# A change to a kernel

A Trainium2 kernel in Tile for eight cores. Each change is traced through the code before it is run; then its result is given, and at the end why.

## The inputs

From the reference program:

~~~python
kernel_name = 'mk_adaln_d1_jaxref_r4_9dfe2f'
~~~

The reference program's inputs, by name, type and shape, before any split over the cores:

~~~text
L0_attn_x: bfloat16 [4, 512, 512]
L0_attn_wq_down: bfloat16 [512, 192]
L0_attn_wq_up: bfloat16 [192, 2048]
L0_attn_wq_rope: bfloat16 [192, 1024]
L0_attn_wkv_down: bfloat16 [512, 128]
L0_attn_wk_up: bfloat16 [128, 2048]
L0_attn_wv_up: bfloat16 [128, 2048]
L0_attn_wk_rope: bfloat16 [512, 64]
L0_attn_wo: bfloat16 [2048, 512]
L0_ffn_router_w: bfloat16 [16, 512]
L0_ffn_w_gate: bfloat16 [16, 512, 352]
L0_ffn_w_up: bfloat16 [16, 512, 352]
L0_ffn_w_down: bfloat16 [16, 352, 512]
L0_ffn_sh_gate: bfloat16 [512, 1408]
L0_ffn_sh_up: bfloat16 [512, 1408]
L0_ffn_sh_down: bfloat16 [1408, 512]
L0_ffn_sh_gate_w: bfloat16 [512, 1]
L0_c: bfloat16 [4, 512]
L0_wmod: bfloat16 [512, 3072]
~~~

## The kernel

This version passes the check below.

~~~python
import numpy as np
import ml_dtypes
import concourse.bass as bass
import concourse.tile as tile
from concourse import mybir
from concourse.libnrt import CoreAddress, get_dma_mask_from_physical
from concourse.replica_groups import logical_to_physical_core_id
BF = mybir.dt.bfloat16
F32 = mybir.dt.float32
ACT = mybir.ActivationFunctionType
ALU = mybir.AluOpType
AX = mybir.AxisListType
NH, HD, RD, QR, KVR = 16, 128, 64, 192, 128
E, IM, ISH = 16, 352, 1408
EPS = 1e-5
ASCALE = 1.0 / float(np.sqrt(HD + RD))
def input_shard_spec():
    return {
        "L0_attn_x": (("core_a", "core_b"), None, None),
        "L0_c": (("core_a", "core_b"), None),
    }
def _slot_tiles(par):
    return [par, 1 - par, 3 - par, 2 + par]
def _tables():
    inv = 1.0 / 10000.0 ** (np.arange(0, RD, 2, dtype=np.float32) / RD)
    out = np.zeros((2, 128, 1792), np.float32)
    for par in range(2):
        tiles = _slot_tiles(par)
        pos = np.concatenate([np.arange(128) + 128 * t for t in tiles])
        fr = np.outer(inv, pos.astype(np.float32))
        out[par, :, 0:512] = np.tile(np.cos(fr), (4, 1))
        out[par, :, 512:1024] = np.tile(np.sin(fr), (4, 1))
        q0 = np.arange(128) + 128 * tiles[0]
        q1 = np.arange(128) + 128 * tiles[2]
        out[par, :, 1024:1280] = np.where(pos[None, :256] > q0[:, None], -1e30, 0.0)
        out[par, :, 1280:1792] = np.where(pos[None, :] > q1[:, None], -1e30, 0.0)
    return out.astype(ml_dtypes.bfloat16)
NCST = 610
def _consts():
    a = np.zeros((128, NCST), np.float32)
    a[:, 0:128] = np.eye(128)
    a[:, 128:256] = np.triu(np.ones((128, 128)))
    a[:, 256:384] = 1.0
    a[:, 384:480] = np.arange(96)[None, :]
    a[:, 480:482] = np.arange(128)[:, None] + np.array([0, 128])[None, :]
    a[:, 482:610] = 4.0 * (np.arange(128)[:, None] == np.arange(128)[None, :] % 16)
    return a.astype(ml_dtypes.bfloat16)
CAP = 96
UPW = 2848
NB = 10
def kernel(tc, ins, outs):
    nc = tc.nc
    PE = mybir.EngineType.PE
    x_d = ins["L0_attn_x"]
    out_d = outs[0]
    pid = nc.sync.partition_id()
    par = pid % 2
    cst_d = nc.inline_tensor(_consts(), name="cst_c")
    tab_d = nc.inline_tensor(_tables(), name="tab_c")
    def pool(name, bufs=1, side="left"):
        return tc.alloc_tile_pool(name=name, bufs=bufs, side=side)
    cp = pool("const")
    shp = pool("shw")
    srl = pool("shr")
    atp = pool("attn")
    rot = pool("rot", bufs=2)
    stp = pool("start", side="right")
    srot = pool("srot", bufs=2, side="right")
    mm = nc.tensor.matmul
    ps = tc.alloc_tile_pool(name="ps", bufs=1, space=bass.MemoryType.PSUM)
    TAGS = {"S0": 1, "S1": 1, "S2": 1, "S3": 1, "pt": 2, "pol": 1, "pso": 1}
    def bank(tag, name, shape=(128, 512), dt=F32):
        return ps.tile(list(shape), dt, name=name, tag=tag, bufs=TAGS[tag])
    turn = [0]
    def any_bank(shape, dt, name):
        turn[0] += 1
        return bank(("S0", "S1", "pt", "S2", "S3", "pt")[turn[0] % 6], name, shape, dt)
    cst = cp.tile([128, NCST], BF, name="cst")
    ident, triu, ones, iota = cst[:, 0:128], cst[:, 128:256], cst[:, 256:384], cst[:, 384:480]
    tokid, rep16 = cst[:, 480:482], cst[0:16, 482:610]
    c_sb = stp.tile([128, 4], BF, name="c_sb")
    x_sb = cp.tile([128, 4, 512], BF, name="x_sb")
    masks = atp.tile([128, 768], BF, name="masks")
    tabs = stp.tile([128, 1024], BF, name="tabs")
    wm = stp.tile([128, 4, 1024], BF, name="wm")
    wm2 = atp.tile([128, 4, 2048], BF, name="wm2")
    wmv = ins["L0_wmod"].rearrange("(p k) n -> p k n", k=4)
    nc.scalar.dma_start(c_sb[:], ins["L0_c"][0, :].rearrange("(p k) -> p k", k=4))
    nc.scalar.dma_start(wm[:, 0, :], wmv[:, 0, 0:1024])
    offs = [par * 128, (1 - par) * 128, (3 - par) * 128, (2 + par) * 128]
    for s in range(4):
        nc.sync.dma_start(x_sb[:, s, :], x_d[0, bass.ds(offs[s], 128), :])
    nc.sync.dma_start(cst[:], cst_d[:, :])
    nc.sync.dma_start(wm[:, 1:4, :], wmv[:, 1:4, 0:1024])
    wkvd = stp.tile([128, 4, 128], BF, name="wkvd")
    nc.sync.dma_start(wkvd[:], ins["L0_attn_wkv_down"].rearrange("(p k) n -> p k n", k=4))
    wkr = stp.tile([128, 4, 64], BF, name="wkr")
    nc.sync.dma_start(wkr[:], ins["L0_attn_wk_rope"].rearrange("(p k) n -> p k n", k=4))
    wqd0 = stp.tile([128, 4, 192], BF, name="wqd0")
    nc.sync.dma_start(wqd0[:], ins["L0_attn_wq_down"].rearrange("(p k) n -> p k n", k=4))
    wku = stp.tile([128, 2048], BF, name="wku")
    nc.sync.dma_start(wku[:], ins["L0_attn_wk_up"][:, :])
    wqu1 = stp.tile([128, 2048], BF, name="wqu1")
    wqu2 = stp.tile([128, 2048], BF, name="wqu2")
    def load_wqu(c):
        nc.sync.dma_start(wqu1[:, c], ins["L0_attn_wq_up"][0:128, c])
        nc.sync.dma_start(wqu2[0:64, c], ins["L0_attn_wq_up"][128:192, c])
        nc.sync.dma_start(wqu2[64:128, c], ins["L0_attn_wq_up"][128:192, c])
    load_wqu(slice(0, 512))
    nc.sync.dma_start(tabs[:], tab_d[bass.ds(par, 1), :, 0:1024].rearrange("o p n -> (o p) n"))
    wqr1 = stp.tile([128, 1024], BF, name="wqr1")
    wqr2 = stp.tile([128, 1024], BF, name="wqr2")
    nc.sync.dma_start(wqr1[:], ins["L0_attn_wq_rope"][0:128, :])
    nc.sync.dma_start(wqr2[0:64, :], ins["L0_attn_wq_rope"][128:192, :])
    nc.sync.dma_start(wqr2[64:128, :], ins["L0_attn_wq_rope"][128:192, :])
    nc.sync.dma_start(masks[:], tab_d[bass.ds(par, 1), :, 1024:1792].rearrange("o p n -> (o p) n"))
    load_wqu(slice(512, 2048))
    nc.sync.dma_start(wm2[:], wmv[:, :, 1024:3072])
    rw = cp.tile([16, 512], BF, name="rw")
    nc.sync.dma_start(rw[:], ins["L0_ffn_router_w"][:, :])
    tokf = cp.tile([128, 2], F32, name="tokf")
    nc.gpsimd.tensor_copy(tokf[:], tokid)
    sgw = cp.tile([128, 4], BF, name="sgw")
    nc.sync.dma_start(sgw[:], ins["L0_ffn_sh_gate_w"].rearrange("(p k) o -> p (k o)", k=4))
    wvu = atp.tile([128, 2048], BF, name="wvu")
    nc.sync.dma_start(wvu[:], ins["L0_attn_wv_up"][:, :])
    wo = atp.tile([128, 16, 512], BF, name="wo")
    nc.sync.dma_start(wo[:], ins["L0_attn_wo"].rearrange("(h p) n -> p h n", p=128))
    shg = shp.tile([128, 2 * UPW], BF, name="shg", tag="sh0", bufs=1)[:, 0:5632].rearrange("p (k n) -> p k n", k=4)
    shu = shp.tile([128, 2 * UPW], BF, name="shu", tag="sh1", bufs=1)[:, 0:5632].rearrange("p (k n) -> p k n", k=4)
    shd = shp.tile([128, 2 * UPW], BF, name="shd", tag="sh2", bufs=1)[:, 0:5632].rearrange("p (j n) -> p j n", j=11)
    nc.sync.dma_start(shg, ins["L0_ffn_sh_gate"].rearrange("(p k) n -> p k n", k=4))
    nc.sync.dma_start(shu, ins["L0_ffn_sh_up"].rearrange("(p k) n -> p k n", k=4))
    nc.sync.dma_start(shd, ins["L0_ffn_sh_down"].rearrange("(j p) n -> p j n", p=128))
    modT = cp.tile([128, 4, 4], F32, name="modT")
    ga_b = atp.tile([128, 512], F32, name="ga_b")
    gb_b = cp.tile([128, 512], F32, name="gb_b")
    x1 = cp.tile([128, 2, 512], F32, name="x1")
    h2n = cp.tile([128, 2, 512], BF, name="h2n")
    h2T = cp.tile([128, 256, 4], BF, name="h2T")
    st = cp.tile([128, 6, 6], F32, name="st")
    mv = cp.tile([128, 6, 2], F32, name="mv")
    rstd = cp.tile([128, 6], F32, name="rstd")
    mhalf = cp.tile([128, 4], F32, name="mhalf")
    nc.gpsimd.memset(mhalf[:], -0.5)
    warm = cp.tile([128, 1], F32, name="warm")
    nc.gpsimd.memset(warm[:], 1.0)
    nc.gpsimd.tensor_tensor(out=warm[:], in0=warm[:], in1=mhalf[:, 0:1], op=ALU.pow)
    ash = cp.tile([128, 11, 256], BF, name="ash")
    rwT = cp.tile([128, 4, 17], BF, name="rwT")
    scb = cp.tile([128, 4, 128], BF, name="scb")
    sc = cp.tile([128, 4], BF, name="sc")
    def ln_rstd(i0, n):
        r = rstd[:, i0:i0 + n]
        nc.gpsimd.tensor_scalar(out=r, in0=mv[:, i0:i0 + n, 1], scalar1=EPS, scalar2=1.0, op0=ALU.add, op1=ALU.mult)
        nc.gpsimd.tensor_tensor(out=r, in0=r, in1=mhalf[:, 0:n], op=ALU.pow)
    core_order = tc.manual_schedule(engines={PE, mybir.EngineType.DVE, mybir.EngineType.Activation, mybir.EngineType.Pool})
    core_order.__enter__()
    wup = stp.tile([128, 512], BF, name="wup")
    nc.vector.memset(wup[:], 0.0)
    pwu = bank("pt", "pwu")
    def keep_warm(n):
        for i in range(n):
            mm(pwu[:], wup[:, 0:128], wup[:], start=True, stop=True)
    keep_warm(25)
    scf = stp.tile([128, 4], F32, name="scf")
    xn = stp.tile([128, 4, 512], BF, name="xn")
    hT = stp.tile([128, 4, 512], BF, name="hT")
    epsc = stp.tile([128, 1], F32, name="epsc")
    nc.vector.memset(epsc[:], EPS)
    nc.scalar.activation(scf[:], c_sb[:], ACT.Exp, scale=-1.0)
    nc.vector.tensor_scalar(out=scf[:], in0=scf[:], scalar1=1.0, scalar2=None, op0=ALU.add)
    nc.vector.reciprocal(scf[:], scf[:])
    nc.vector.tensor_tensor(out=sc[:], in0=c_sb[:], in1=scf[:], op=ALU.mult)
    for s in range(4):
        nc.vector.bn_stats(st[:, s, :], x_sb[:, s, :])
        nc.vector.bn_aggr(mv[:, s, :], st[:, s, :])
    std = stp.tile([128, 4], F32, name="std")
    nc.scalar.activation(std[:], mv[:, 0:4, 1], ACT.Sqrt, bias=epsc[:, 0:1], scale=1.0)
    nc.scalar.activation(scf[:], scf[:], ACT.Exp)
    nc.vector.reciprocal(rstd[:, 0:4], std[:])
    for s in range(4):
        nc.vector.tensor_scalar(out=xn[:, s, :], in0=x_sb[:, s, :], scalar1=mv[:, s, 0:1], scalar2=rstd[:, s:s + 1], op0=ALU.subtract, op1=ALU.mult)
    xnv = xn[:].rearrange("p s (h f) -> p s f h", f=4)
    def mod_cols(w, first, tag="pol", later=False):
        psm = bank(tag, "psm", (128, 8))
        wk = w.rearrange("p k (m h f) -> p k m f h", m=2, f=4)
        for mi in range(2):
            for f in range(4):
                for k in range(4):
                    mm(psm[:, mi * 4 + f:mi * 4 + f + 1], wk[:, k, mi, f, :], sc[:, k:k + 1], start=(k == 0), stop=(k == 3))
        def put():
            nc.vector.tensor_copy(modT[:, first, :], psm[:, 0:4])
            nc.vector.tensor_scalar(out=modT[:, first + 1, :], in0=psm[:, 4:8], scalar1=1.0, scalar2=None, op0=ALU.add)
        return put if later else put()
    pst = [bank(f"S{f}", "pst", (128, 512), BF) for f in range(4)]
    for s in range(4):
        for f in range(4):
            nc.tensor.transpose(pst[f][:, s * 128:(s + 1) * 128], xnv[:, s, f, :], ident)
        if s == 1:
            mod_cols(wm[:], 0)
    keep_warm(4)
    for f in range(4):
        if f % 2 == 0:
            nc.vector.tensor_scalar(out=hT[:, f, :], in0=pst[f][:], scalar1=modT[:, 1, f:f + 1], scalar2=modT[:, 0, f:f + 1], op0=ALU.mult, op1=ALU.add)
        else:
            nc.scalar.activation(hT[:, f, :], pst[f][:], ACT.Identity, bias=modT[:, 0, f:f + 1], scale=modT[:, 1, f:f + 1])
    wkrA = stp.tile([128, 4, 2, 4, 32], BF, name="wkrA")
    wqd = stp.tile([128, 4, 128], BF, name="wqd")
    for j in range(2):
        nc.gpsimd.tensor_copy(wqd[:, :, j * 64:(j + 1) * 64], wqd0[:, :, 128:192])
    for j in range(4):
        nc.gpsimd.tensor_copy(wkrA[:, :, :, j, :], wkr[:].rearrange("p k (two d) -> p k two d", two=2))
    cosT = tabs[:, 0:512]
    sinT = tabs[:, 512:1024]
    csq = stp.tile([128, 2, 2, 256], BF, name="csq")
    for ab in range(2):
        nc.gpsimd.tensor_copy(csq[:, 0, ab, :].rearrange("p (s t) -> p s t", s=2), cosT.rearrange("p (s t) -> p s t", s=4)[:, 0::2, :])
        nc.gpsimd.tensor_copy(csq[:, 1, ab, :].rearrange("p (s t) -> p s t", s=2), sinT.rearrange("p (s t) -> p s t", s=4)[:, 0::2, :])
    w1v = stp.tile([128, 4, 2, 128], BF, name="w1v")
    w2v = stp.tile([128, 4, 128], BF, name="w2v")
    for ab in range(2):
        nc.gpsimd.tensor_copy(w1v[:, :, ab, :].rearrange("p g (j d) -> p g j d", d=32),
                              wqr1[:].rearrange("p (g j two d) -> p two g j d", g=4, j=4, two=2)[:, ab, :, :, :])
    for ab in range(2):
        r = slice(64 * ab, 64 * ab + 64)
        nc.gpsimd.tensor_copy(w2v[r, :, :].rearrange("p g (j d) -> p g j d", d=32),
                              wqr2[r, :].rearrange("p (g j two d) -> p two g j d", g=4, j=4, two=2)[:, ab, :, :, :])
    for k in range(4):
        nc.gpsimd.tensor_copy(scb[:, k, :], sc[:, k:k + 1].to_broadcast([128, 128]))
    kvT = atp.tile([128, 512], BF, name="kvT")
    psk = bank("pso", "psk")
    for f in range(4):
        mm(psk[:], wkvd[:, f, :], hT[:, f, :], start=(f == 0), stop=(f == 3))
    nc.scalar.copy(kvT[:], psk[:])
    ql1 = stp.tile([128, 256], BF, name="ql1")
    ql2 = stp.tile([128, 256], BF, name="ql2")
    hown = hT[:].rearrange("p f (s t) -> p f s t", s=4)
    psq = bank("pol", "psq")
    for f in range(4):
        mm(psq[:, 0:256], wqd0[:, f, 0:128], hown[:, f, 0::2, :], start=(f == 0), stop=(f == 3))
    for f in range(4):
        mm(psq[:, 256:512], wqd[:, f, :], hown[:, f, 0::2, :], start=(f == 0), stop=(f == 3))
    nc.scalar.copy(ql1[:], psq[:, 0:256])
    nc.vector.tensor_copy(ql2[:], psq[:, 256:512])
    kr = atp.tile([128, 2, 512], BF, name="kr")
    kps = []
    def k_rope(ab):
        p = bank(f"S{ab}", "psr")
        for f in range(4):
            mm(p[:], wkrA[:, f, ab, :, :].rearrange("p a b -> p (a b)"), hT[:, f, :], start=(f == 0), stop=(f == 3))
        kps.append(p)
    wkT = stp.tile([128, 16, 128], BF, name="wkT")
    def wk_trans(g):
        pw = bank("pt", "pw", (128, 512), BF)
        for j in range(4):
            h = 4 * g + j
            nc.tensor.transpose(pw[:, j * 128:(j + 1) * 128], wku[:, h * 128:(h + 1) * 128], ident)
        o = wkT[:, 4 * g:4 * g + 4, :].rearrange("p a b -> p (a b)")
        if g >= 2:
            nc.scalar.copy(o, pw[:])
        else:
            nc.vector.tensor_copy(o, pw[:])
    qr = atp.tile([128, 4, 2, 256], BF, name="qr")
    qabs = atp.tile([128, 16, 256], BF, name="qabs")
    def q_rope(gp, tags):
        pr = [bank(tags[ab], "pr") for ab in range(2)]
        for i in range(2):
            for ab in range(2):
                mm(pr[ab][:, i * 256:(i + 1) * 256], w1v[:, 2 * gp + i, ab, :], ql1[:], start=(i == 0), stop=False, skip_group_check=True)
        for i in range(2):
            for ab in range(2):
                r = slice(64 * ab, 64 * ab + 64)
                mm(pr[ab][:, i * 256:(i + 1) * 256], w2v[r, 2 * gp + i, :], ql2[r, :], start=False, stop=True, skip_group_check=True, tile_position=(64 * ab, 0))
        qraw[gp] = rope_raw(pr)
    qraw = {}
    def rope_raw(pr, raw=None, abs_=(0, 1)):
        if raw is None:
            raw = srot.tile([128, 2, 512], BF, name="raw", bufs=3)
        for ab in abs_:
            nc.scalar.copy(raw[:, ab, :], pr[ab][:])
        return raw
    def rope_mul(eng, raw, tq, tab, c, ab):
        n = c.stop - c.start
        for cs in range(2):
            eng.tensor_tensor(out=tq[:, 2 * ab + cs, 0:n], in0=raw[:, ab, c], in1=tab[cs][:, 0:n], op=ALU.mult)
    def rope_sum(eng, tq, o0, o1, n):
        eng.tensor_tensor(out=o0, in0=tq[:, 0, 0:n], in1=tq[:, 3, 0:n], op=ALU.subtract)
        eng.tensor_tensor(out=o1, in0=tq[:, 2, 0:n], in1=tq[:, 1, 0:n], op=ALU.add)
    bg = []
    def bg_run(n):
        for _ in range(min(n, len(bg))):
            bg.pop(0)()
    def q_turn_bg(g):
        c = slice(256 * (g % 2), 256 * (g % 2) + 256)
        raw = qraw[g // 2]
        tq = srot.tile([128, 4, 256], BF, name="tqq")
        for ab in range(2):
            for cs in range(2):
                bg.append(lambda ab=ab, cs=cs: nc.gpsimd.tensor_tensor(out=tq[:, 2 * ab + cs, :], in0=raw[:, ab, c], in1=csq[:, cs, 0, :], op=ALU.mult))
        bg.append(lambda: nc.gpsimd.tensor_tensor(out=qr[:, g, 0, :], in0=tq[:, 0, :], in1=tq[:, 3, :], op=ALU.subtract))
        bg.append(lambda: nc.gpsimd.tensor_tensor(out=qr[:, g, 1, :], in0=tq[:, 2, :], in1=tq[:, 1, :], op=ALU.add))
    def q_turn(g, eng):
        c = slice(256 * (g % 2), 256 * (g % 2) + 256)
        tq = srot.tile([128, 4, 256], BF, name="tqq")
        for ab in range(2):
            rope_mul(eng, qraw[g // 2], tq, [csq[:, cs, 0, :] for cs in range(2)], c, ab)
        rope_sum(eng, tq, qr[:, g, 0, :], qr[:, g, 1, :], 256)
    qcs = {}
    def q_content(g, tags):
        pq = [bank(tags[b], "pq") for b in range(2)]
        for j in range(4):
            h = 4 * g + j
            mm(pq[j % 2][:, (j // 2) * 256:(j // 2 + 1) * 256], wqu1[:, h * 128:(h + 1) * 128], ql1[:], start=(j < 2), stop=False, skip_group_check=True)
        for j in range(4):
            h = 4 * g + j
            r = slice(64 * (j % 2), 64 * (j % 2) + 64)
            mm(pq[j % 2][:, (j // 2) * 256:(j // 2 + 1) * 256], wqu2[r, h * 128:(h + 1) * 128], ql2[r, :], start=False, stop=True, skip_group_check=True, tile_position=(64 * (j % 2), 0))
        qc = srot.tile([128, 2, 512], BF, name="qc")
        nc.scalar.copy(qc[:, 0, :], pq[0][:])
        nc.vector.tensor_copy(qc[:, 1, :], pq[1][:])
        qcs[g] = qc
    def q_absorb(g, tags):
        for b in range(2):
            pq2 = bank(tags[b], "pq2")
            for i in range(2):
                mm(pq2[:, i * 256:(i + 1) * 256], wkT[:, 4 * g + 2 * i + b, :], qcs[g][:, b, i * 256:(i + 1) * 256], start=True, stop=True)
            o = qabs[:, 4 * g + b:4 * g + b + 3:2, :]
            i_ = pq2[:].rearrange("p (i t) -> p i t", i=2)
            if b == 0 or g < 2:
                nc.scalar.copy(o, i_)
            else:
                nc.vector.tensor_copy(o, i_)
    kvt = atp.tile([128, 4, 128], BF, name="kvt")
    def kv_trans():
        pst2 = bank("pt", "pst2", (128, 512), BF)
        for s in range(4):
            nc.tensor.transpose(pst2[:, s * 128:(s + 1) * 128], kvT[:, s * 128:(s + 1) * 128], ident)
        nc.vector.tensor_copy(kvt[:].rearrange("p a b -> p (a b)"), pst2[:])
    wk_trans(0)
    kv_trans()
    k_rope(0)
    kraw = rope_raw(kps, None, (0,))
    ktq = xn
    rope_mul(nc.vector, kraw, ktq, [cosT, sinT], slice(0, 512), 0)
    wk_trans(1)
    k_rope(1)
    rope_raw(kps, kraw, (1,))
    q_content(0, ("S2", "S3"))
    rope_mul(nc.vector, kraw, ktq, [cosT, sinT], slice(0, 512), 1)
    q_rope(0, ("S0", "S1"))
    rope_sum(nc.vector, ktq, kr[:, 0, :], kr[:, 1, :], 512)
    q_absorb(0, ("pol", "pso"))
    wk_trans(2)
    q_turn(0, nc.vector)
    q_content(1, ("S2", "S3"))
    wk_trans(3)
    ew = {}
    wd = {}
    late = {}
    def load_up(e, t, eng):
        eng.memset(t[:, 2816:2848], 0.0)
        nc.sync.dma_start(t[:, 0:1408].rearrange("p (k n) -> p k n", k=4), ins["L0_ffn_w_gate"][e].rearrange("(p k) n -> p k n", k=4))
        nc.sync.dma_start(t[:, 1408:2816].rearrange("p (k n) -> p k n", k=4), ins["L0_ffn_w_up"][e].rearrange("(p k) n -> p k n", k=4))
        ew[e] = t
    def load_down(e, t):
        v = t.rearrange("p (j n) -> p j n", j=3)
        nc.sync.dma_start(v[:, 0:2, :], ins["L0_ffn_w_down"][e, 0:256, :].rearrange("(j p) n -> p j n", p=128))
        nc.sync.dma_start(v[0:96, 2, :], ins["L0_ffn_w_down"][e, 256:352, :])
        wd[e] = v
    def start_experts():
        late["p"] = pool("expw", side="right")
        for e in range(NB):
            load_up(e, late["p"].tile([128, 2 * 1536], BF, name=f"ew{e}", tag=f"ew{e}", bufs=1)[:], nc.gpsimd)
    groups = [(1, 0), (0, 0), (1, 1), (1, 2), (1, 3), (0, 1), (0, 2), (0, 3)]
    LATE = 1
    NG = len(groups)
    T = {}
    WQ = {0: 256, 1: 512}
    def s_main(i, j):
        if i >= NG:
            return
        qt, g = groups[i]
        W = WQ[qt]
        T["S", i, j] = bank(f"S{j}", "S")
        mm(T["S", i, j][:, 0:W], qabs[:, 4 * g + j, qt * 128:(qt + 1) * 128], kvT[:, 0:W], start=True, stop=False)
    def s_rope(i):
        if i >= NG:
            return
        qt, g = groups[i]
        W = WQ[qt]
        for ab in range(2):
            for j in range(4):
                r = slice(32 * j, 32 * j + 32)
                mm(T["S", i, j][:, 0:W], qr[r, g, ab, qt * 128:(qt + 1) * 128], kr[r, ab, 0:W], start=False, stop=(ab == 1), tile_position=(32 * j, 0))
        T["P", i] = []
        T["D", i] = []
        T["n", i] = rot.tile([128, 4], F32, name="nmax", bufs=3)
        T["r", i] = rot.tile([128, 4], F32, name="rs", bufs=3)
        T["rr", i] = rot.tile([128, 4], F32, name="rr", bufs=3)
    def row_max(i, j):
        qt, g = groups[i]
        W = WQ[qt]
        mask = masks[:, 0:256] if qt == 0 else masks[:, 256:768]
        T["sm", i, j] = rot.tile([128, 512], F32, name="sm", bufs=3)
        nc.vector.tensor_tensor_reduce(out=T["sm", i, j][:, 0:W], in0=T["S", i, j][:, 0:W], in1=mask, scale=-ASCALE, scalar=1e30, op0=ALU.add, op1=ALU.min, accum_out=T["n", i][:, j:j + 1])
    def row_exp(i, j):
        W = WQ[groups[i][0]]
        pr_ = rot.tile([128, 512], BF, name="pr_", bufs=7)
        nc.scalar.activation(pr_[:, 0:W], T["sm", i, j][:, 0:W], ACT.Exp, bias=T["n", i][:, j:j + 1], scale=-1.0, accum_out=T["r", i][:, j:j + 1])
        T["P", i].append(pr_)
    def row_diag(i, j):
        rr = T["rr", i]
        nc.vector.reciprocal(rr[:, j:j + 1], T["r", i][:, j:j + 1])
        dg = rot.tile([128, 128], BF, name="dg", bufs=7)
        nc.gpsimd.tensor_scalar(out=dg[:], in0=ident, scalar1=rr[:, j:j + 1], scalar2=1.0, op0=ALU.mult, op1=ALU.mult)
        T["D", i].append(dg)
        bg_run(2 if j == 2 else 1)
    def p_trans(i, j):
        if not 0 <= i < NG:
            return
        qt, g = groups[i]
        W = WQ[qt]
        nk = W // 128
        if j == 0:
            T["PT", i] = rot.tile([128, 4, 4, 128], BF, name="PT")
        pt = bank("pt", "pt")
        for t in range(nk):
            mm(pt[:, t * 128:(t + 1) * 128], T["P", i][j][:, t * 128:(t + 1) * 128], T["D", i][j][:], start=True, stop=True)
        eng = nc.scalar.copy if j == 2 else nc.vector.tensor_copy
        eng(T["PT", i][:, 0:nk, j, :], pt[:, 0:W].rearrange("p (t q) -> p t q", q=128))
    def av(i):
        qt, g = groups[i]
        nk = WQ[qt] // 128
        pol = bank("pol", "pol")
        for t in range(nk):
            mm(pol[:], kvt[:, t, :], T["PT", i][:, t, :, :].rearrange("p a b -> p (a b)"), start=(t == 0), stop=(t == nk - 1))
        T["pol", i] = pol
    def av_out(i):
        ol = rot.tile([128, 512], BF, name="ol")
        nc.scalar.copy(ol[:], T["pol", i][:])
        T["ol", i] = ol
    def vup(i):
        qt, g = groups[i]
        poh = bank("pol", "poh")
        for j in range(4):
            mm(poh[:, j * 128:(j + 1) * 128], wvu[:, (4 * g + j) * 128:(4 * g + j + 1) * 128], T["ol", i][:, j * 128:(j + 1) * 128], start=True, stop=True)
        oh = ash[:, 9:11, :].rearrange("p a b -> p (a b)") if i == LATE else rot.tile([128, 512], BF, name="oh")[:]
        nc.scalar.copy(oh, poh[:])
        T["oh", i] = oh
    def wout(i, j, late=False):
        if not 0 <= i < NG or (i == LATE and not late):
            return
        qt, g = groups[i]
        if g == 0 and j == 0:
            T["pso"] = bank("pso", "pso")
        mm(T["pso"][:], T["oh", i][:, j * 128:(j + 1) * 128], wo[:, 4 * g + j, :], start=(g == 0 and j == 0), stop=(g == 3 and j == 3))
        if g == 3 and j == 3:
            t1 = rot.tile([128, 512], F32, name="sgn", bufs=1)
            nc.vector.tensor_tensor(out=t1[:], in0=T["pso"][:], in1=ga_b[:], op=ALU.mult)
            T["t1", qt] = t1
    def residual(qt):
        nc.vector.tensor_tensor(out=x1[:, qt, :], in0=T["t1", qt][:], in1=x_sb[:, 2 * qt, :], op=ALU.add)
        nc.vector.bn_stats(st[:, 4 + qt, :], x1[:, qt, :])
        nc.vector.bn_aggr(mv[:, 4 + qt, :], st[:, 4 + qt, :])
        ln_rstd(4 + qt, 1)
    def ln_out(qt):
        nc.vector.tensor_scalar(out=h2n[:, qt, :], in0=x1[:, qt, :], scalar1=mv[:, 4 + qt, 0:1], scalar2=rstd[:, 4 + qt:5 + qt], op0=ALU.subtract, op1=ALU.mult)
    h2v = h2n[:].rearrange("p s (h f) -> p s f h", f=4)
    def h2_trans(s, tags):
        for h in range(2):
            pst = bank(tags[h], "pst3", (128, 2, 128), BF)
            for f in range(2):
                nc.tensor.transpose(pst[:, f, :], h2v[:, s, 2 * h + f, :], ident)
            for f in range(2):
                k = 2 * h + f
                o = h2T[:, s * 128:(s + 1) * 128, k]
                if h == 0:
                    nc.vector.tensor_scalar(out=o, in0=pst[:, f, :], scalar1=modT[:, 3, k:k + 1], scalar2=modT[:, 2, k:k + 1], op0=ALU.mult, op1=ALU.add)
                else:
                    nc.scalar.activation(o, pst[:, f, :], ACT.Identity, bias=modT[:, 2, k:k + 1], scale=modT[:, 3, k:k + 1])
    def gate_raw(off, gt):
        psg = bank("pt", "psg")
        for k in range(4):
            mm(psg[:], scb[:, k, :], wm2[:, k, off:off + 512], start=(k == 0), stop=(k == 3))
        return lambda: nc.scalar.mul(gt[:], psg[:], 2.0)
    def gate_fix(gt, tmp):
        nc.scalar.activation(tmp[:], gt[:], ACT.Abs)
        nc.vector.tensor_scalar(out=gt[:], in0=gt[:], scalar1=0.0, scalar2=0.5, op0=ALU.is_ge, op1=ALU.subtract)
        nc.vector.scalar_tensor_tensor(out=gt[:], in0=tmp[:], scalar=0.5, in1=gt[:], op0=ALU.max, op1=ALU.mult)
    def mod2():
        put = mod_cols(wm2[:, :, 512:1536], 2, "pt", True)
        prw = bank("pt", "prw", (128, 4, 16), BF)
        for f in range(4):
            nc.tensor.transpose(prw[:, f, :], rw[:].rearrange("e (h f) -> e f h", f=4)[:, f, :], ident[0:16, 0:16])
        def out():
            put()
            nc.vector.tensor_copy(rwT[:, :, 0:16], prw[:])
            nc.vector.tensor_copy(rwT[:, :, 16:17], sgw[:].rearrange("p (k o) -> p k o", o=1))
        return out
    def shared_up(s, j):
        pg = any_bank([128, 2, 128], F32, "pgs")
        for w, W in enumerate((shg, shu)):
            for f in range(4):
                mm(pg[:, w, :], W[:, f, j * 128:(j + 1) * 128], h2T[:, s * 128:(s + 1) * 128, f], start=(f == 0), stop=(f == 3))
        sl = srl.tile([128, 128], BF, name="sls", bufs=3)
        nc.scalar.activation(sl[:], pg[:, 0, :], ACT.Silu)
        nc.vector.tensor_tensor(out=ash[:, j, s * 128:(s + 1) * 128], in0=pg[:, 1, :], in1=sl[:], op=ALU.mult)
    for j in range(4):
        s_main(0, j)
    q_absorb(1, ("pol", "pso"))
    s_rope(0)
    q_rope(1, ("pol", "pso"))
    for i in range(NG):
        mid = 2 <= i
        row_max(i, 0)
        row_exp(i, 0)
        if i > 0:
            row_diag(i - 1, 3)
        p_trans(i - 1, 0)
        row_max(i, 1)
        p_trans(i - 1, 1)
        if mid:
            av(i - 2)
            av_out(i - 2)
        if i == 1:
            q_absorb(2, ("pol", "pso"))
        s_main(i + 1, 0)
        row_exp(i, 1)
        p_trans(i - 1, 2)
        s_main(i + 1, 1)
        if i == 2:
            q_absorb(3, ("pso", "pt"))
        row_max(i, 2)
        row_exp(i, 2)
        if i == 0:
            mod2()()
            q_content(2, ("pol", "pso"))
            gates = [gate_raw(0, ga_b)]
        wout(i - 3, 0)
        row_max(i, 3)
        row_diag(i, 0)
        wout(i - 3, 1)
        p_trans(i - 1, 3)
        s_main(i + 1, 2)
        if i == 0:
            gates.append(gate_raw(1536, gb_b))
        if mid:
            vup(i - 2)
        row_diag(i, 1)
        if i == 1:
            q_content(3, ("pol", "pso"))
        wout(i - 3, 2)
        wout(i - 3, 3)
        row_exp(i, 3)
        if i == 0:
            for g in gates:
                g()
        s_main(i + 1, 3)
        s_rope(i + 1)
        row_diag(i, 2)
        if i == 0:
            q_turn(1, nc.vector)
        if i < 2:
            q_turn_bg(2 + i)
        if i == 3:
            bg_run(99)
            srot.release()
            stp.release()
            start_experts()
        if i == 5:
            gate_fix(ga_b, rot.tile([128, 512], F32, name="sgn", bufs=1))
    row_diag(7, 3)
    residual(1)
    ln_out(1)
    core_order.__exit__(None, None, None)
    pe_order = tc.manual_schedule(engines={PE, mybir.EngineType.Pool})
    pe_order.__enter__()
    av(6)
    av_out(6)
    p_trans(7, 0)
    p_trans(7, 1)
    for j in range(4):
        wout(LATE, j, True)
    p_trans(7, 2)
    p_trans(7, 3)
    wout(5, 0)
    wout(5, 1)
    vup(6)
    wout(5, 2)
    wout(5, 3)
    h2_trans(1, ("S0", "S1"))
    av(7)
    av_out(7)
    for j in range(4):
        wout(6, j)
    shared_up(1, 0)
    vup(7)
    shared_up(1, 1)
    for j in range(4):
        wout(7, j)
    residual(0)
    ln_out(0)
    shared_up(1, 2)
    rot.release()
    atp.release()
    fp = pool("ffn")
    fr = pool("ffnr", bufs=2)
    for e in range(0, 9, 3):
        t = fp.tile([128, 3 * 1536], BF, name=f"wd{e}")
        for q in range(3):
            load_down(e + q, t[:, 1536 * q:1536 * (q + 1)])
    lg = fp.tile([128, 2, 17], F32, name="lg")
    m8 = fp.tile([128, 2, 8], F32, name="m8")
    dl = fp.tile([128, 2, 16], F32, name="dl")
    ex = fp.tile([128, 2, 16], F32, name="ex")
    exs = fp.tile([128, 2], F32, name="exs")
    mk = fp.tile([128, 2, 16], BF, name="mk")
    pm = fp.tile([128, 2, 16], F32, name="pm")
    s4 = fp.tile([128, 2], F32, name="s4")
    comb = fp.tile([128, 2, 16], BF, name="comb")
    sg = fp.tile([128, 2], F32, name="sg")
    posm = fp.tile([128, 2, 16], BF, name="posm")
    most = fp.tile([128, 1], mybir.dt.int32, name="most")
    posi = fp.tile([128, 3, 2, 16], mybir.dt.int32, name="posi")
    lo = fp.tile([128, 2, 16, 16], BF, name="lo")
    hi = fp.tile([128, 2, 16, 6], BF, name="hi")
    ix16 = fp.tile([16, 96], BF, name="ix16")
    ix = fp.tile([128, 96], mybir.dt.uint16, name="ix")
    hs = fp.tile([128, 16, 96, 4], BF, name="hs", tag="big", bufs=1)
    Sw = fp.tile([128, 2, 3, 16, 32], BF, name="Sw")
    def route_logits():
        plg = any_bank([128, 2, 17], F32, "plg")
        for s in range(2):
            for f in range(4):
                mm(plg[:, s, :], h2T[:, s * 128:(s + 1) * 128, f], rwT[:, f, :], start=(f == 0), stop=(f == 3))
        nc.vector.tensor_copy(lg[:], plg[:])
        for s in range(2):
            nc.vector.max(m8[:, s, :], lg[:, s, 0:16])
        nc.vector.tensor_tensor(out=mk[:], in0=lg[:, :, 0:16], in1=m8[:, :, 3:4].to_broadcast([128, 2, 16]), op=ALU.is_ge)
        nc.vector.tensor_tensor(out=dl[:], in0=lg[:, :, 0:16], in1=m8[:, :, 0:1].to_broadcast([128, 2, 16]), op=ALU.subtract)
        nc.scalar.activation(dl[:], dl[:], ACT.Tanh, scale=0.5)
    def route_pos():
        pcs = any_bank([128, 2, 16], F32, "pcs")
        mm(pcs[:, 0, :], triu, mk[:, 0, :], start=True, stop=True)
        mm(pcs[:, 1, :], ones, mk[:, 0, :], start=True, stop=False)
        mm(pcs[:, 1, :], triu, mk[:, 1, :], start=False, stop=True)
        nc.vector.tensor_tensor(out=posm[:], in0=pcs[:], in1=mk[:], op=ALU.mult)
        nc.vector.tensor_scalar(out=posi[:, 0, :, :], in0=posm[:], scalar1=-1.0, scalar2=None, op0=ALU.add)
        nc.vector.tensor_scalar(out=posi[:, 1, :, :], in0=posi[:, 0, :, :], scalar1=15, scalar2=None, op0=ALU.bitwise_and)
        nc.vector.tensor_scalar(out=posi[:, 2, :, :], in0=posi[:, 0, :, :], scalar1=4, scalar2=None, op0=ALU.arith_shift_right)
        for o, n, k in ((hi, 6, 2), (lo, 16, 1)):
            io = iota[:, 0:n].rearrange("p (a b r) -> p a b r", a=1, b=1).to_broadcast([128, 2, 16, n])
            pw = posi[:, k, :, :].rearrange("p s (e q) -> p s e q", q=1).to_broadcast([128, 2, 16, n])
            nc.vector.tensor_tensor(out=o[:], in0=io, in1=pw, op=ALU.is_equal)
        for s in range(2):
            nc.vector.tensor_scalar(out=hi[:, s, :, :], in0=hi[:, s, :, :], scalar1=tokf[:, s:s + 1], scalar2=None, op0=ALU.mult)
        nc.vector.tensor_scalar(out=posm[:], in0=posm[:], scalar1=-1.0, scalar2=None, op0=ALU.add)
        nc.vector.reduce_max(most[:], pcs[:, 1, :], axis=AX.X)
    def route_index(part):
        if part == 0:
            pix = any_bank([16, 96], F32, "pix")
            for e in range(E):
                for s in range(2):
                    mm(pix[:, 6 * e:6 * e + 6], lo[:, s, e, :], hi[:, s, e, :], start=(s == 0), stop=(s == 1))
            nc.vector.tensor_copy(ix16[:], pix[:])
        else:
            pix = any_bank([128, 96], F32, "pix2")
            mm(pix[:], rep16, ix16[:], start=True, stop=True)
            nc.vector.tensor_copy(ix[:], pix[:])
    def gather(e):
        nc.gpsimd.indirect_copy(hs[:, e:e + 2, :, :].rearrange("p e r f -> p (e r) f"), h2T[:], ix[:, 6 * e:6 * e + 12], True)
    def route_weights():
        nc.vector.tensor_scalar(out=ex[:], in0=dl[:], scalar1=-1.0, scalar2=1.0, op0=ALU.mult, op1=ALU.add)
        nc.vector.reciprocal(ex[:], ex[:])
        nc.vector.scalar_tensor_tensor(out=ex[:], in0=dl[:], scalar=1.0, in1=ex[:], op0=ALU.add, op1=ALU.mult)
        nc.vector.tensor_tensor(out=pm[:], in0=ex[:], in1=mk[:], op=ALU.mult)
        nc.vector.reduce_sum(exs[:], ex[:], axis=AX.X)
        nc.vector.reduce_sum(s4[:], pm[:], axis=AX.X)
        nc.vector.scalar_tensor_tensor(out=s4[:], in0=exs[:], scalar=1e-9, in1=s4[:], op0=ALU.mult, op1=ALU.max)
        nc.vector.reciprocal(s4[:], s4[:])
        nc.vector.tensor_tensor(out=comb[:], in0=pm[:], in1=s4[:].rearrange("p (s o) -> p s o", o=1).to_broadcast([128, 2, 16]), op=ALU.mult)
        nc.scalar.activation(sg[:], lg[:, :, 16], ACT.Tanh, scale=0.5)
        nc.vector.tensor_scalar(out=sg[:], in0=sg[:], scalar1=1.0, scalar2=0.5, op0=ALU.add, op1=ALU.mult)
    def one_hot(s, i):
        io = iota[:, 32 * i:32 * i + 32].rearrange("p (o r) -> p o r", o=1).to_broadcast([128, 16, 32])
        pw = posm[:, s, :].rearrange("p (e q) -> p e q", q=1).to_broadcast([128, 16, 32])
        cw = comb[:, s, :].rearrange("p (e q) -> p e q", q=1).to_broadcast([128, 16, 32])
        S = fr.tile([128, 16, 32], BF, name="S")
        nc.vector.tensor_tensor(out=S[:], in0=io, in1=pw, op=ALU.is_equal)
        nc.vector.tensor_tensor(out=Sw[:, s, i, :, :], in0=S[:], in1=cw, op=ALU.mult)
    acc = fp.tile([128, 2, 512], F32, name="acc")
    def shared_down(s):
        py = bank(("pol", "pso")[s], "py")
        for j in range(11):
            mm(py[:], ash[:, j, s * 128:(s + 1) * 128], shd[:, j, :], start=(j == 0), stop=(j == 10))
        return py
    def shared_out(s, py):
        nc.vector.scalar_tensor_tensor(out=acc[:, s, :], in0=py[:], scalar=sg[:, s:s + 1], in1=gb_b[:], op0=ALU.mult, op1=ALU.mult)
        nc.vector.tensor_tensor(out=acc[:, s, :], in0=acc[:, s, :], in1=x1[:, s, :], op=ALU.add)
    gate_fix(gb_b, fp.tile([128, 512], F32, name="gtmp"))
    for j in range(3, 11):
        shared_up(1, j)
    py1 = shared_down(1)
    h2_trans(0, ("pt", "pt"))
    route_logits()
    for j in range(11):
        shared_up(0, j)
        if j == 1:
            route_pos()
        if j == 6:
            route_index(0)
        if j == 9:
            route_index(1)
            for e in range(0, E, 2):
                gather(e)
            route_weights()
    for k in range(2):
        t = shp.tile([128, 2 * UPW], BF, name=f"up{k}", tag=f"sh{k}", bufs=1)
        for q in range(2):
            load_up(NB + 2 * k + q, t[:, UPW * q:UPW * (q + 1)], nc.vector)
    py0 = shared_down(0)
    t = shp.tile([128, 2 * UPW], BF, name="up2", tag="sh2", bufs=1)
    for q in range(2):
        load_up(NB + 4 + q, t[:, UPW * q:UPW * (q + 1)], nc.vector)
    shared_out(1, py1)
    shared_out(0, py0)
    STt = fp.tile([128, 12, 2, 128], BF, name="STt")
    def slot_trans(i):
        pstw = any_bank([128, 4, 2, 128], BF, "pstw")
        for qd in range(4):
            for s in range(2):
                nc.tensor.transpose(pstw[:, qd, s, :], Sw[:, s, i, 4 * qd:4 * qd + 4, :].rearrange("p a b -> p (a b)"), ident)
        if i == 1:
            nc.scalar.copy(STt[:, i::3, :, :], pstw[:])
        else:
            nc.vector.tensor_copy(STt[:, i::3, :, :], pstw[:])
    ae = {}
    def overflow():
        ov = fp.tile([128, 8192], BF, name="ov", tag="big", bufs=1)
        ovw = ov[:, 0:2816]
        ovd = ov[:, 2816:4352].rearrange("p (j n) -> p j n", j=3)
        ova = ov[:, 4352:5120].rearrange("p (j n) -> p j n", j=3)
        ovs = ov[:, 5120:5376]
        ovy = fr.tile([128, 512], F32, name="ovy", bufs=1)
        ovc = fr.tile([128, 2, 16], F32, name="ovc", bufs=1)
        with tc.If(n_most > CAP):
            nc.vector.scalar_tensor_tensor(out=ovc[:], in0=posm[:], scalar=CAP - 0.5, in1=comb[:], op0=ALU.is_gt, op1=ALU.mult)
            with tc.For_i(0, E) as e:
                nc.scalar.dma_start(ovw[:, 0:1408].rearrange("p (k n) -> p k n", k=4), ins["L0_ffn_w_gate"][bass.ds(e, 1)].rearrange("o (p k) n -> p (o k) n", k=4))
                nc.scalar.dma_start(ovw[:, 1408:2816].rearrange("p (k n) -> p k n", k=4), ins["L0_ffn_w_up"][bass.ds(e, 1)].rearrange("o (p k) n -> p (o k) n", k=4))
                nc.scalar.dma_start(ovd[:, 0:2, :], ins["L0_ffn_w_down"][bass.ds(e, 1), 0:256, :].rearrange("o (j p) n -> p (o j) n", p=128))
                nc.scalar.dma_start(ovd[0:96, 2, :], ins["L0_ffn_w_down"][bass.ds(e, 1), 256:352, :].rearrange("o p n -> (o p) n"))
                for j in range(3):
                    m = 128 if j < 2 else 96
                    pgu = bank("pol", "pgu", (128, 2, 256))
                    for w in range(2):
                        for f in range(4):
                            c = 1408 * w + f * IM + j * 128
                            mm(pgu[0:m, w, :], ovw[:, c:c + m], h2T[:, :, f], start=(f == 0), stop=(f == 3))
                    nc.scalar.activation(ovs[0:m, :], pgu[0:m, 0, :], ACT.Silu)
                    nc.vector.tensor_tensor(out=ova[0:m, j, :], in0=pgu[0:m, 1, :], in1=ovs[0:m, :], op=ALU.mult)
                for s in range(2):
                    pd = bank("pso", "pd")
                    for j in range(3):
                        k = 128 if j < 2 else 96
                        mm(pd[:], ova[0:k, j, s * 128:(s + 1) * 128], ovd[0:k, j, :], start=(j == 0), stop=(j == 2))
                    nc.vector.scalar_tensor_tensor(out=ovy[:], in0=pd[:], scalar=ovc[:, s, bass.ds(e, 1)], in1=gb_b[:], op0=ALU.mult, op1=ALU.mult)
                    nc.vector.tensor_tensor(out=acc[:, s, :], in0=acc[:, s, :], in1=ovy[:], op=ALU.add)
    def expert_up(e):
        pg = any_bank([128, 3, 96], F32, "pg")
        pu = any_bank([128, 3, 96], F32, "pu")
        for p_, o in ((pg, 0), (pu, 1408)):
            for j in range(3):
                for f in range(4):
                    c = o + f * IM + j * 128
                    mm(p_[:, j, :], ew[e][:, c:c + 128], hs[:, e, :, f], start=(f == 0), stop=(f == 3))
        sl = fr.tile([128, 3, 96], BF, name="sle", bufs=3)
        nc.scalar.activation(sl[:], pg[:], ACT.Silu)
        a = fp.tile([128, 3, 96], BF, name=f"ae{e}")
        nc.vector.tensor_tensor(out=a[:], in0=pu[:], in1=sl[:], op=ALU.mult)
        ae[e] = a
    for e in range(E):
        expert_up(e)
        if e < 4:
            t = late["p"].tile([128, 2 * 1536], BF, name=f"wdx{e}", tag=f"ew{e}", bufs=1)
            for q in range(2):
                if 9 + 2 * e + q < E:
                    load_down(9 + 2 * e + q, t[:, 1536 * q:1536 * (q + 1)])
        if 2 <= e < 8:
            one_hot((e - 2) % 2, (e - 2) // 2)
        if e in (6, 8, 10):
            slot_trans((e - 6) // 2)
    n_most = nc.values_load(most[127:128, 0:1], engines=mybir.ALL_ENGINES, min_val=0, max_val=256)
    overflow()
    every = fp.tile([128, 8, 2, 2, 256], BF, name="every", tag="big", bufs=1)
    for c in range(2):
        for r in range(1, 8):
            nc.gpsimd.memset(every[:, r, c, :, :], 0.0)
    pacc = [bank(("pol", "pso")[s], f"pacc{s}", (128, 2, 256)) for s in range(2)]
    tiles = [(qd, i) for qd in range(4) for i in range(3)]
    ys = {}
    def down(c, n):
        py = any_bank([128, 2, 256], F32, "pyq")
        for u in range(2):
            qd, i = tiles[2 * n + u]
            for j in range(3):
                k = 128 if j < 2 else 96
                for q in range(4):
                    e = 4 * qd + q
                    mm(py[32 * q:32 * q + 32, u, :], ae[e][0:k, j, 32 * i:32 * i + 32], wd[e][0:k, j, c * 256:(c + 1) * 256], start=(j == 0), stop=(j == 2), tile_position=(0, 32 * q))
        y = fr.tile([128, 2, 256], BF, name="y", bufs=8)
        for u in range(2):
            nc.vector.tensor_tensor(out=y[:, u, :], in0=py[:, u, :], in1=gb_b[:, c * 256:(c + 1) * 256], op=ALU.mult)
        ys[n] = y
    def scatter(c, n, s):
        for u in range(2):
            mm(pacc[s][:, c, :], STt[:, 2 * n + u, s, :], ys[n][:, u, :], start=(n == 0 and u == 0), stop=(n == 5 and u == 1))
    def finish(c, s):
        nc.vector.tensor_tensor(out=every[:, 0, c, s, :], in0=pacc[s][:, c, :], in1=acc[:, s, c * 256:(c + 1) * 256], op=ALU.add)
    def send(c, ss, sem):
        w = every[:, :, c, ss, :]
        for arm in tc.SwitchCoreId([mybir.EngineType.Pool], n=128):
            r = arm.logical % 8
            to, ca = peer(arm.logical - r, arm.node_id_4)
            if r != 0:
                cc.remote_dma(w[:, r], w[:, 0], remote_sem=sem, pid=ca.pnc, routing_id=ca.rid,
                              dma_engine_mask=get_dma_mask_from_physical(int(arm) % 128, to))
            else:
                n_in = 0
                for r2 in range(1, 8):
                    fr2 = logical_to_physical_core_id(arm.logical + r2, arm.node_id_4)
                    n_in += bin(get_dma_mask_from_physical(fr2, to)).count("1")
                cc.wait_inc(sem, n_in, acquire=[w[:, 1:8]])
    def store(c, s):
        for pr2 in range(2):
            t = _slot_tiles(pr2)[2 * s]
            eng = nc.sync if pr2 == 0 else nc.scalar
            eng.dma_start(out_d[:, t * 128:(t + 1) * 128, c * 256:(c + 1) * 256].rearrange("b p n -> p b n"), every[:, pr2::2, c, s, :])
    def peer(k, node):
        phys = logical_to_physical_core_id(k, node)
        return phys, CoreAddress.from_physical(phys)
    with tc.collective(replica_groups=[list(range(8))], shared_outs=[every[:]], sems=3) as cc:
        cc.wait_entry_barrier(synchronizes=[every[:, 1:8, :, :, :]])
        for n in range(3):
            down(0, n)
        for n in range(3, 6):
            down(0, n)
        for n in range(6):
            for s in range(2):
                scatter(0, n, s)
        for n in range(3):
            down(1, n)
        for s in range(2):
            finish(0, s)
        send(0, slice(0, 2), cc.sems[0])
        for n in range(3, 6):
            down(1, n)
        for s in range(2):
            for n in range(6):
                scatter(1, n, s)
            finish(1, s)
            send(1, slice(s, s + 1), cc.sems[1 + s])
            if s == 0:
                for s2 in range(2):
                    store(0, s2)
            store(1, s)
    pe_order.__exit__(None, None, None)
    ps.release()
    fr.release()
    fp.release()
    late["p"].release()
    srl.release()
    shp.release()
    cp.release()
~~~

## The check

Each version is built for the chip and then run in the instruction-level simulator with its race detector on. The run must end, and the outputs must be finite and agree with the reference within bounds. A version can fail by a data race, a semaphore race, a deadlock, NaN or inf, wrong values, a read of memory that it has not written, or a refusal by the build. The simulator fills memory that was never written with NaN and refuses most reads of bytes that still belong to an earlier tile. Tile gives a tile its slot at its first write; tiles of one tag take their slots in the order in which the code first writes them, while other ready work may be reordered; a deadlock over slots is found when the kernel is built. The race detector takes semaphore waits and drains, with what follows from them, as order. Queue order serves between TensorE's matmuls and transposes, except in the row-tile case below; on another engine it does not order a compute instruction's write after an earlier compute instruction's read, whatever the distance. It also counts as data races, when nothing orders them, two engines on one PSUM bank and 32-partition quadrant, reads included; two matmuls from different row tiles of one tiling mode into one bank and quadrant; and two Pool instructions in which different Q7 cores both read or both write the same 16 partitions, the cores being counted from each operand's start partition. A wait on an engine's compute instruction covers its earlier compute instructions. Most reads of SBUF or PSUM bytes last written under another tensor's name are refused, padding included.

## Change 1, to the kernel above

~~~diff
--- before.py
+++ after.py
@@ -484,9 +484,10 @@
         for k in range(4):
             mm(psg[:], scb[:, k, :], wm2[:, k, off:off + 512], start=(k == 0), stop=(k == 3))
         return lambda: nc.scalar.mul(gt[:], psg[:], 2.0)
-    def gate_fix(gt, tmp):
+    def gate_sign(gt, tmp):
         nc.scalar.activation(tmp[:], gt[:], ACT.Abs)
         nc.vector.tensor_scalar(out=gt[:], in0=gt[:], scalar1=0.0, scalar2=0.5, op0=ALU.is_ge, op1=ALU.subtract)
+    def gate_mul(gt, tmp):
         nc.vector.scalar_tensor_tensor(out=gt[:], in0=tmp[:], scalar=0.5, in1=gt[:], op0=ALU.max, op1=ALU.mult)
     def mod2():
         put = mod_cols(wm2[:, :, 512:1536], 2, "pt", True)
@@ -539,6 +540,11 @@
             gates = [gate_raw(0, ga_b)]
         wout(i - 3, 0)
         row_max(i, 3)
+        if i == 5:
+            gtmp = rot.tile([128, 512], F32, name="sgn", bufs=1)
+            gate_sign(ga_b, gtmp)
+        if i == 6:
+            gate_mul(ga_b, gtmp)
         row_diag(i, 0)
         wout(i - 3, 1)
         p_trans(i - 1, 3)
@@ -568,8 +574,6 @@
             srot.release()
             stp.release()
             start_experts()
-        if i == 5:
-            gate_fix(ga_b, rot.tile([128, 512], F32, name="sgn", bufs=1))
     row_diag(7, 3)
     residual(1)
     ln_out(1)
@@ -622,6 +626,7 @@
     sg = fp.tile([128, 2], F32, name="sg")
     posm = fp.tile([128, 2, 16], BF, name="posm")
     most = fp.tile([128, 1], mybir.dt.int32, name="most")
+    cnt = fp.tile([128, 16], mybir.dt.int32, name="cnt")
     posi = fp.tile([128, 3, 2, 16], mybir.dt.int32, name="posi")
     lo = fp.tile([128, 2, 16, 16], BF, name="lo")
     hi = fp.tile([128, 2, 16, 6], BF, name="hi")
@@ -657,6 +662,7 @@
             nc.vector.tensor_scalar(out=hi[:, s, :, :], in0=hi[:, s, :, :], scalar1=tokf[:, s:s + 1], scalar2=None, op0=ALU.mult)
         nc.vector.tensor_scalar(out=posm[:], in0=posm[:], scalar1=-1.0, scalar2=None, op0=ALU.add)
         nc.vector.reduce_max(most[:], pcs[:, 1, :], axis=AX.X)
+        nc.vector.tensor_scalar(out=cnt[:], in0=pcs[:, 1, :], scalar1=1.0, scalar2=float(CAP), op0=ALU.max, op1=ALU.min)
     def route_index(part):
         if part == 0:
             pix = any_bank([16, 96], F32, "pix")
@@ -668,6 +674,17 @@
             pix = any_bank([128, 96], F32, "pix2")
             mm(pix[:], rep16, ix16[:], start=True, stop=True)
             nc.vector.tensor_copy(ix[:], pix[:])
+    sin_, sout = {}, {}
+    def route_shapes():
+        _, n = nc.values_load_multi_w_load_instructions(cnt[127:128, :], engines=[PE], min_val=1, max_val=CAP,
+                                                        skip_runtime_bounds_check_because="clamped to 1..CAP by the vector engine")
+        four, one = nc.tensor.to_reg(4), nc.tensor.to_reg(1)
+        rest = [(one, one)] * 3
+        for e in range(0, E, 2):
+            regs = [nc.tensor.shape_register(2 * e + k) for k in range(4)]
+            nc.tensor.move_shape(regs, [[(four, n[e])] + rest, [(one, n[e])] + rest, [(four, n[e + 1])] + rest, [(one, n[e + 1])] + rest])
+            for k in range(2):
+                sin_[e + k], sout[e + k] = regs[2 * k], regs[2 * k + 1]
     def gather(e):
         nc.gpsimd.indirect_copy(hs[:, e:e + 2, :, :].rearrange("p e r f -> p (e r) f"), h2T[:], ix[:, 6 * e:6 * e + 12], True)
     def route_weights():
@@ -698,7 +715,9 @@
     def shared_out(s, py):
         nc.vector.scalar_tensor_tensor(out=acc[:, s, :], in0=py[:], scalar=sg[:, s:s + 1], in1=gb_b[:], op0=ALU.mult, op1=ALU.mult)
         nc.vector.tensor_tensor(out=acc[:, s, :], in0=acc[:, s, :], in1=x1[:, s, :], op=ALU.add)
-    gate_fix(gb_b, fp.tile([128, 512], F32, name="gtmp"))
+    gtmp = fp.tile([128, 512], F32, name="gtmp")
+    gate_sign(gb_b, gtmp)
+    gate_mul(gb_b, gtmp)
     for j in range(3, 11):
         shared_up(1, j)
     py1 = shared_down(1)
@@ -719,6 +738,7 @@
         t = shp.tile([128, 2 * UPW], BF, name=f"up{k}", tag=f"sh{k}", bufs=1)
         for q in range(2):
             load_up(NB + 2 * k + q, t[:, UPW * q:UPW * (q + 1)], nc.vector)
+    route_shapes()
     py0 = shared_down(0)
     t = shp.tile([128, 2 * UPW], BF, name="up2", tag="sh2", bufs=1)
     for q in range(2):
@@ -727,7 +747,7 @@
     shared_out(0, py0)
     STt = fp.tile([128, 12, 2, 128], BF, name="STt")
     def slot_trans(i):
-        pstw = any_bank([128, 4, 2, 128], BF, "pstw")
+        pstw = bank(("pol", "pso")[i % 2], "pstw", (128, 4, 2, 128), BF)
         for qd in range(4):
             for s in range(2):
                 nc.tensor.transpose(pstw[:, qd, s, :], Sw[:, s, i, 4 * qd:4 * qd + 4, :].rearrange("p a b -> p (a b)"), ident)
@@ -767,19 +787,27 @@
                         mm(pd[:], ova[0:k, j, s * 128:(s + 1) * 128], ovd[0:k, j, :], start=(j == 0), stop=(j == 2))
                     nc.vector.scalar_tensor_tensor(out=ovy[:], in0=pd[:], scalar=ovc[:, s, bass.ds(e, 1)], in1=gb_b[:], op0=ALU.mult, op1=ALU.mult)
                     nc.vector.tensor_tensor(out=acc[:, s, :], in0=acc[:, s, :], in1=ovy[:], op=ALU.add)
+    upb = []
+    def up_banks():
+        for k in range(3):
+            upb.append([bank(t, "up", (128, 3, 96)) for t in (("S0", "S1"), ("S2", "S3"), ("pt", "pt"))[k]])
     def expert_up(e):
-        pg = any_bank([128, 3, 96], F32, "pg")
-        pu = any_bank([128, 3, 96], F32, "pu")
+        pg, pu = upb[e % 3]
+        full = e < 3
         for p_, o in ((pg, 0), (pu, 1408)):
             for j in range(3):
                 for f in range(4):
                     c = o + f * IM + j * 128
-                    mm(p_[:, j, :], ew[e][:, c:c + 128], hs[:, e, :, f], start=(f == 0), stop=(f == 3))
+                    o_, h_ = p_[:, j, :], hs[:, e, :, f]
+                    if not full:
+                        o_, h_ = o_.shape_from_register(sout[e]), h_.shape_from_register(sin_[e])
+                    mm(o_, ew[e][:, c:c + 128], h_, start=(f == 0), stop=(f == 3))
         sl = fr.tile([128, 3, 96], BF, name="sle", bufs=3)
         nc.scalar.activation(sl[:], pg[:], ACT.Silu)
         a = fp.tile([128, 3, 96], BF, name=f"ae{e}")
         nc.vector.tensor_tensor(out=a[:], in0=pu[:], in1=sl[:], op=ALU.mult)
         ae[e] = a
+    up_banks()
     for e in range(E):
         expert_up(e)
         if e < 4:
~~~

### Trace

**Step 1. Hunks in order.**
- `gate_fix` becomes `gate_sign` (ACT Abs, DVE is_ge/subtract) and `gate_mul` (DVE max/mult), on `gt` and `tmp`.
- In the attention loop the `sgn` tile of `rot` (bufs=1) is made at i=5, and `gate_mul` runs at i=6. The old call at the end of i=5 goes.
- `cnt` [128,16] int32 is added in `fp`; `route_pos` writes it from `pcs[:, 1, :]`.
- `route_shapes` loads 16 counts into PE registers and fills shape registers 0 to 31. It is called before `shared_down(0)`.
- The `gb_b` gate is now two calls with one `gtmp`.
- `slot_trans` moves from `any_bank` to tags `pol`/`pso`.
- `up_banks` makes six PSUM tiles on S0, S1, S2, S3, pt, pt. `expert_up` reuses them as `upb[e % 3]`, and from e=3 on the matmuls take register shapes.

**Step 2. Does `sgn` collide with `t1`?** `wout` also makes a `sgn` tile, but only at g=3, j=3. Group 4 is (1,3), so its call is `wout(i - 3, 3)` at i=7. The gate's tile is written by Abs at i=5 and last read by `gate_mul(ga_b, gtmp)` at i=6. The `t1` write is therefore later in the code, and its wait is for an instruction already ahead of it on the same DVE list. No cycle arises. The second `t1` comes from `wout(7, 3)`, after `residual(1)` has read the first.

**Step 3. Is `ga_b` finished before use, and is the arithmetic the same?** Its raw value is put at i=0 by the `gates` loop. i=5 leaves Abs in `gtmp` and ±0.5 in `ga_b`; i=6 forms max(tmp, 0.5)·(±0.5). The only reader is the `t1` multiply, first at i=7. For `gb_b` both halves are adjacent, and its first reader, `shared_out`, is far later. The Python name `gtmp` is rebound after the loop, when the old tile has no further use. Values are unchanged.

**Step 4. What does `cnt` hold?** `pcs[:, 1, :]` is ones·mk0 plus triu·mk1. At partition 127 the triu column sums all 128 rows, so it is the whole count over 256 tokens. `op0=ALU.max` with 1.0 and `op1=ALU.min` with 96 give 1..96, exact small integers when written as int32. The operand is one PSUM fp32 input on VectorE with an SBUF output, which the Trainium skill's PSUM page allows. The bank's readers are all DVE instructions, so no second engine joins. Row 127 is written before `values_load_multi_w_load_instructions(cnt[127:128, :]...)`, since `route_pos` runs at j=1 and `route_shapes` follows the whole loop. The growth is 64 bytes per partition.

**Step 5. Do the shape registers have the right numbers?**
- e=0: registers 0, 1, 2, 3; `sin_[0]`=0, `sout[0]`=1, `sin_[1]`=2, `sout[1]`=3.
- e=6: 12 to 15, serving experts 6 and 7.
- e=14: 28 to 31.

All 32 are distinct, so none is overwritten before use. Each list entry is (step, count): (4, n) for input, (1, n) for output, then three (1, 1). `hs[:, e, :, f]` steps 4 elements over 96 slots, and `p_[:, j, :]` steps 1. The start offset still comes from the access pattern, so j=2 begins at column 192. Input and output counts are the same n[e]. Both are written and used on PE, whose order is fixed by `pe_order`. The limit on PE registers and the builder's handling of `shape_from_register` are not in the printed lines, and the Trainium skill does not say how a matmul takes one. This remains the open risk.

**Step 6. Can Silu read unwritten PSUM?** `nc.scalar.activation(sl[:], pg[:], ACT.Silu)` reads all 288 columns.
- e=0 writes S0/S1, e=1 S2/S3, e=2 the two pt slots. `full = e < 3` makes each write all three j blocks of 96 columns, on 128 partitions.
- e=3 reuses S0/S1 with n[3] columns per block; the remainder is expert 0's result, under the same tile.
- e=15 uses S0/S1 again, after e=12.

So no column is NaN or carries another tile's name. The line that closes it is `full = e < 3` together with tiles created once.

**Step 7. Do the written bits survive variable widths?** For each j, f=0 starts and clears the bank's bits, then sets the n columns; f=1..3 name the same columns and add. The next j's start clears bits but not data, per the PSUM page of the Trainium skill, and block j is already complete. One group is open at a time. Accumulation is right.

**Step 8. Do stale columns change the result?** Slots at and beyond the count now hold old finite products in `ae[e]`, which `down` multiplies. `one_hot` compares `iota` with `posm`, the token's rank from 0, so a slot ≥ count matches no token routed to that expert. Unrouted tokens have posm −1. `Sw`, and hence `STt`, is zero in those rows, and zero times finite is zero. A zero count becomes one column, gathered with index 0. A count above 96 clamps to 96, and the overflow branch takes the rest as before. The outputs agree.

**Step 9. Is there a PSUM slot deadlock?** The six `up` tiles take slots at their first writes and hold them through e=13, 14, 15. During that span `slot_trans` runs at e=6, 8, 10; left on `any_bank` it would have waited on those banks. It now asks for pol, pso, pol. `py1` (pso) and `py0` (pol) are read by both `shared_out` calls before the loop. The third transpose tile waits only for the DVE copy of the first, independent of later PE work. Each `pstw` is 1024 bf16 elements, exactly 2 KiB. The overflow branch and `pacc` use pol/pso afterwards; `down` takes S and pt tiles only after expert 15. No cycle appears.

**Step 10. Are there races in reuse?** Expert e+3's first matmul rewrites the banks that ACT (`pg`) and DVE (`pu`) read for expert e. These are the same tiles, so Tile's bank tracking orders write after read; `pg` and `pu` lie in different banks, so ACT and DVE do not meet. `hs` goes to `ov` through tag `big` only after the last expert. A dynamic operand counted by its full static range would be conservative here.

**Step 11. Weighing.** No fault follows from the printed lines. The riskiest new access is the whole-bank Silu read after a shortened write, closed by `full = e < 3` and by the zero rows of `Sw`. The residual doubt is a builder refusal over the register shapes or register count. The forecast is that the version will pass.

Verdict before the run: it passes the check (chance of passing: 79 in 100).

### Result

The version passed the check.

## Why change 1 passed

A near version read memory that it had not written, or went out of bounds:

~~~text
concourse.bass_interp.WorkerFailure: Worker process crashed during simulation: 1 (exit code 1), 2 (exit code 1), 3 (exit code 1), 4 (exit code 1), 5 (exit code 1), 6 (exit code 1), 7 (exit code 1), 8 (exit code 1)
Worker 1 raised RuntimeError: Attempt to read data for psum tensor pg_1868 (id: 154) accessed memory that's potentially conflicting with
- S_870 (line 73, id: 74)
- pgs_1509 (line 73, id: 132)
- pix_1681 (line 73, 
~~~

From that version to this one:

~~~diff
--- before.py
+++ after.py
@@ -748,5 +748,5 @@
     STt = fp.tile([128, 12, 2, 128], BF, name="STt")
     def slot_trans(i):
-        pstw = any_bank([128, 4, 2, 128], BF, "pstw")
+        pstw = bank(("pol", "pso")[i % 2], "pstw", (128, 4, 2, 128), BF)
         for qd in range(4):
             for s in range(2):
@@ -788,12 +788,19 @@
                     nc.vector.scalar_tensor_tensor(out=ovy[:], in0=pd[:], scalar=ovc[:, s, bass.ds(e, 1)], in1=gb_b[:], op0=ALU.mult, op1=ALU.mult)
                     nc.vector.tensor_tensor(out=acc[:, s, :], in0=acc[:, s, :], in1=ovy[:], op=ALU.add)
+    upb = []
+    def up_banks():
+        for k in range(3):
+            upb.append([bank(t, "up", (128, 3, 96)) for t in (("S0", "S1"), ("S2", "S3"), ("pt", "pt"))[k]])
     def expert_up(e):
-        pg = any_bank([128, 3, 96], F32, "pg")
-        pu = any_bank([128, 3, 96], F32, "pu")
+        pg, pu = upb[e % 3]
+        full = e < 3
         for p_, o in ((pg, 0), (pu, 1408)):
             for j in range(3):
                 for f in range(4):
                     c = o + f * IM + j * 128
-                    mm(p_[:, j, :].shape_from_register(sout[e]), ew[e][:, c:c + 128], hs[:, e, :, f].shape_from_register(sin_[e]), start=(f == 0), stop=(f == 3))
+                    o_, h_ = p_[:, j, :], hs[:, e, :, f]
+                    if not full:
+                        o_, h_ = o_.shape_from_register(sout[e]), h_.shape_from_register(sin_[e])
+                    mm(o_, ew[e][:, c:c + 128], h_, start=(f == 0), stop=(f == 3))
         sl = fr.tile([128, 3, 96], BF, name="sle", bufs=3)
         nc.scalar.activation(sl[:], pg[:], ACT.Silu)
@@ -801,4 +808,5 @@
         nc.vector.tensor_tensor(out=a[:], in0=pu[:], in1=sl[:], op=ALU.mult)
         ae[e] = a
+    up_banks()
     for e in range(E):
         expert_up(e)
~~~

The risk lies in the read that stays full while the writes shrink. `nc.scalar.activation(sl[:], pg[:], ACT.Silu)` and the DVE multiply of `pu` read 3 × 96 = 288 columns, but from e=3 each matmul writes only n[e] columns per block.

Two things keep this right. `up_banks()` makes six tiles once, and `pg, pu = upb[e % 3]` gives each expert one of three pairs. `full = e < 3` makes experts 0, 1 and 2, one per pair, write all 288 columns. Later columns at or beyond n[e] therefore hold an older product under the same tensor's name.

The near version made a fresh `pg` and `pu` per expert through `any_bank` and put `shape_from_register(sout[e])` on every matmul. Its message names a read of `pg_1868` that met bytes of `S_870`, `pgs_1509` and a `pix` tile, earlier tenants of the bank. The lines shown do not name the reading instruction, but the Silu is the only instruction in `expert_up` that takes `pg` as an input. The rule comes from the check: most reads of bytes last written under another tensor's name are refused.

The old columns do no harm to values. They are finite, and `one_hot` leaves `Sw` zero for every slot at or beyond the count, so that slot's row in `STt` is zero.

On a chip. No chip run of this version is shown, and a pass in the simulator leaves that open.

The trace in hindsight. Step 6 decided it: it traced experts 0 to 2 filling the three pairs and named `full = e < 3`; step 8 added the zero rows.

Step 11 has a false phrase, "whole-bank Silu read": 288 fp32 columns are 1152 of a bank's 2048 bytes, as step 6's own count implies. Steps 8 and 11 also speak of zero rows of `Sw`: there a slot lies along the free axis, and it becomes a row only in `STt`.

Steps 5 and 10 left the builder's handling of `shape_from_register`, the register limit and the tracking of dynamic operands to lines not printed. The pass settles that this build accepted them and that no race was reported in this run. Step 9's account of `slot_trans` left on `any_bank` beside the held tiles is not run. The recounted registers (12 to 15, 28 to 31), slots, banks and loop trips agree with the code.

To carry over. When matmuls into PSUM get a run-time width while a later engine still reads the full width, check that every column read was first written under that same tile's name, and that stale columns are finite and meet a zero weight.
